# A change to a kernel

A Trainium2 kernel in Tile. Each change is traced through the code before it is run; then its result is given, and at the end why.

## The inputs

From the reference program:

~~~python
kernel_name = 'mk_xattn_ffn_d1_seqx_r4_1a9166'
~~~

The reference program's inputs, by name, type and shape:

~~~text
x: float32 [16, 100, 256]
ctx_768: float32 [16, 361, 192]
L0_xattn_Wq: float32 [256, 1024]
L0_xattn_Wkv: float32 [192, 2048]
L0_xattn_Wproj: float32 [1024, 256]
L0_xattn_bproj: float32 [256]
L0_ffn_router_w: float32 [7, 256]
L0_ffn_routing_bias: float32 [7]
L0_ffn_sw1: float32 [704, 256]
L0_ffn_sw2: float32 [256, 704]
L0_ffn_sw3: float32 [704, 256]
L0_ffn_ew1: float32 [7, 704, 256]
L0_ffn_ew2: float32 [7, 256, 704]
L0_ffn_ew3: float32 [7, 704, 256]
~~~

## The kernel

This version passes the check below. Lines that stand in the diff are not repeated here, as marked.

~~~python
from collections import deque
from contextlib import ExitStack
import concourse.bass as bass
import concourse.tile as tile
from concourse import mybir
# ... lines 6 to 11 stand in the diff
AF = mybir.ActivationFunctionType
ALU = mybir.AluOpType
AX = mybir.AxisListType
PSUM = bass.MemoryType.PSUM
B, LQ, C = 16, 100, 256
LKV, CTX = 361, 192
H, DK = 16, 64
I, E = 704, 7
P = 128
# ... lines 21 to 27 stand in the diff
NI = I // P
HALF = I - NI * P
GROUPS = ((0, 1, 2), (3, 4, 5), (6, 7, 8), (9, 10, 11, 12))
NS = (N - E) // P + E
IA = 3 * P
# ... lines 33 to 38 stand in the diff
    ctx: ExitStack,
    tc: tile.TileContext,
    x: bass.AP,
    ctxT: bass.AP,
    wq: bass.AP,
    wkv: bass.AP,
    wproj: bass.AP,
    bproj: bass.AP,
    rwT: bass.AP,
    rbias: bass.AP,
    w13: bass.AP,
    w2: bass.AP,
    wex: bass.AP,
    out: bass.AP,
):
    nc = tc.nc
    def rows(t):
# ... lines 56 to 61 stand in the diff
    coef = const.tile([P, NT], F32, name="coef")
    ident = const.tile([P, P], F32, name="ident")
    eps = const.tile([P, 1], F32, name="eps")
    rank = const.tile([P, E], F32, name="rank")
    rw_sb = const.tile([P, 2, E], F32, name="rw_sb")
    rb_sb = const.tile([P, E], F32, name="rb_sb")
    bp_sb = const.tile([P, C], F32, name="bp_sb")
    onehot = const.tile([P, NT + 1, E], F32, name="onehot")
    below = const.tile([P, P], F32, name="below")
    ones = const.tile([P, P], F32, name="ones")
    steps128 = const.tile([P, NT], F32, name="steps128")
    slot_no = const.tile([1, NS], F32, name="slot_no")
    tri = const.tile([P, E, E], F32, name="tri")
    entry = const.tile([P, NT, 2], I32, name="entry")
    slots = const.tile([P, NS, 2], I32, name="slots")
    empty = const.tile([P, NS, 2], I32, name="empty")
    place = const.tile([P, NT], U32, name="place")
    w_at = const.tile([1, NS], I32, name="w_at")
    w13_sb = const.tile([P, 2, 2 * I], F32, name="w13_sb")
    w2_sb = const.tile([P, NI + 1, C], F32, name="w2_sb")
# ... lines 82 to 96 stand in the diff
        nc.gpsimd.memset(rank[:, e : e + 1], float(E - e))
        nc.gpsimd.memset(tri[:, e, :], 0.0)
        if e:
            nc.gpsimd.memset(tri[:, e, :e], 1.0)
    for j in range(NT):
        nc.gpsimd.memset(steps128[:, j : j + 1], float(j * P))
    for j in range(NS):
        nc.gpsimd.memset(slot_no[:, j : j + 1], float(j))
    nc.gpsimd.memset(ones, 1.0)
    nc.gpsimd.memset(below, 1.0)
    nc.gpsimd.affine_select(below, below, [[1, P]], ALU.is_gt, 0.0, base=0, channel_multiplier=-1)
    nc.gpsimd.iota(entry[:, :, 0:1], [[P, NT], [0, 1]], base=0, channel_multiplier=1)
    nc.gpsimd.memset(empty[:, :, 0:1], N)
# ... lines 110 to 143 stand in the diff
                    lp[:, i, :], xT[:, k, ts(t, P)], rw_sb[:, k, :], start=(k == 0), stop=(k == 1)
                )
        def over_experts(a):
            return a[:, :n].unsqueeze(2).to_broadcast([P, n, E])
        lg = small.tile([P, 4, E], F32, name="lg")
        pr = small.tile([P, 4, E], F32, name="pr")
        eq = small.tile([P, 4, E], F32, name="eq")
        sat = small.tile([P, 4, E], F32, name="sat")
        top = small.tile([P, 4], F32, name="top")
        tw = small.tile([P, 4], F32, name="tw")
        bias = rb_sb.unsqueeze(1).to_broadcast([P, n, E])
        nc.vector.tensor_tensor(lg[:, :n], lp[:, :n], bias, ALU.add)
        nc.vector.tensor_scalar(lg[:, :n], lg[:, :n], -50.0, 50.0, ALU.max, ALU.min)
        nc.scalar.activation(pr[:, :n], lg[:, :n], AF.Exp, scale=-1.0)
        nc.vector.tensor_scalar(pr[:, :n], pr[:, :n], 1.0, None, ALU.add)
        nc.vector.reciprocal(pr[:, :n], pr[:, :n])
        nc.vector.tensor_reduce(top[:, :n], pr[:, :n], AX.X, ALU.max)
        nc.vector.tensor_tensor(eq[:, :n], pr[:, :n], over_experts(top), ALU.is_equal)
        nc.vector.tensor_scalar(sat[:, :n], lg[:, :n], 6.0, None, ALU.is_gt)
        nc.vector.tensor_tensor(sat[:, :n], sat[:, :n], eq[:, :n], ALU.mult)
        lmax = small.tile([P, 4], F32, name="lmax")
        nc.vector.tensor_reduce(lmax[:, :n], lg[:, :n], AX.X, ALU.max)
        nc.vector.tensor_tensor(eq[:, :n], lg[:, :n], over_experts(lmax), ALU.is_equal)
        nc.vector.tensor_tensor(eq[:, :n], eq[:, :n], sat[:, :n], ALU.max)
        nc.vector.tensor_tensor(
            eq[:, :n], eq[:, :n], rank.unsqueeze(1).to_broadcast([P, n, E]), ALU.mult
        )
        nc.vector.tensor_reduce(lmax[:, :n], eq[:, :n], AX.X, ALU.max)
        nc.vector.tensor_tensor(
            onehot[:, t0 : t0 + n, :], eq[:, :n], over_experts(lmax), ALU.is_equal
        )
        if tiles[-1] == NT - 1:
            nc.vector.memset(onehot[LAST:, NT - 1, :], 0.0)
        nc.vector.tensor_scalar(top[:, :n], top[:, :n], 1e-8, 1.0 - 1e-8, ALU.max, ALU.min)
        nc.vector.tensor_scalar(tw[:, :n], top[:, :n], 0.5, 1e-8, ALU.add, ALU.add)
        nc.vector.tensor_scalar(tw[:, :n], tw[:, :n], 0.5, 2.0, ALU.max, ALU.min)
        nc.vector.reciprocal(tw[:, :n], tw[:, :n])
        nc.vector.tensor_scalar(coef[:, t0 : t0 + n], tw[:, :n], 0.5, None, ALU.mult)
# ... lines 182 to 189 stand in the diff
                rp[:, t + 1 :, :],
                ones,
                onehot[:, t : t + 1, :].to_broadcast([P, NT - t, E]),
                start=False,
                stop=(t == NT - 1),
            )
        before = small.tile([P, NT + 1, E], F32, name="before", bufs=1)
        nc.vector.tensor_copy(before, rp)
        over = small.tile([P, E, NT], F32, name="over", bufs=1)
        nc.vector.tensor_tensor(
            over,
            before[:, NT, :].unsqueeze(2).to_broadcast([P, E, NT]),
            steps128.unsqueeze(1).to_broadcast([P, E, NT]),
            ALU.is_gt,
        )
        tiles_of = small.tile([P, E], F32, name="tiles_of", bufs=1)
        nc.vector.tensor_reduce(tiles_of, over, AX.X, ALU.add)
        low = small.tile([P, E, E], F32, name="low", bufs=1)
        nc.vector.tensor_tensor(low, tri, tiles_of.unsqueeze(1).to_broadcast([P, E, E]), ALU.mult)
        first = small.tile([P, E], F32, name="first", bufs=1)
        nc.vector.tensor_reduce(first, low, AX.X, ALU.add)
        at = small.tile([P, E], F32, name="at_e", bufs=1)
        nc.vector.tensor_scalar(at, first, float(P), None, ALU.mult)
        pos = small.tile([P, NT, E], F32, name="pos", bufs=1)
        nc.vector.tensor_tensor(
            pos, before[:, :NT, :], at.unsqueeze(1).to_broadcast([P, NT, E]), ALU.add
        )
        nc.vector.tensor_tensor(pos, pos, onehot[:, :NT, :], ALU.mult)
        posf = small.tile([P, NT], F32, name="posf", bufs=1)
        nc.vector.tensor_reduce(posf, pos, AX.X, ALU.add)
        nc.vector.tensor_copy(place, posf)
        for t in range(NT):
            r = rows(t)
            nc.gpsimd.indirect_dma_start(
                out=slots_d,
                out_offset=bass.IndirectOffsetOnAxis(ap=place[:r, t : t + 1], axis=0),
                in_=entry[:r, t, :],
                in_offset=None,
            )
        nc.sync.dma_start(slots, slots_d.rearrange("(k p) two -> p k two", p=P))
        past = small.tile([1, NS, E - 1], F32, name="past", bufs=1)
        nc.vector.tensor_tensor(
            past,
            slot_no.unsqueeze(2).to_broadcast([1, NS, E - 1]),
            first[:1, 1:].unsqueeze(1).to_broadcast([1, NS, E - 1]),
            ALU.is_ge,
        )
        exp = small.tile([1, NS], F32, name="exp", bufs=1)
        nc.vector.tensor_reduce(exp, past, AX.X, ALU.add)
# ... lines 239 to 283 stand in the diff
                        wq_sb[:, k, ts(c, P)],
                        xT[:, k, ts(g, QG * LQ)],
                        start=(k == 0),
                        stop=(k == 1),
                    )
                nc.vector.tensor_scalar(
# ... lines 290 to 396 stand in the diff
                )
            nc.vector.tensor_tensor(acc[:r, t, :], pp[:r, :C], acc[:r, t, :], ALU.add)
        def finished(b):
            work = []
            for t in range(NT):
                if b * LQ < min((t + 1) * P, N) <= (b + 1) * LQ:
# ... lines 403 to 448 stand in the diff
        nc.sync.dma_start(wex_sb[:, ts(e, WE)], wex[e])
    NG = 3
    xgs, bgs = [], []
    for i in range(NG):
        xgs.append(ew.tile([P, C], F32, name=f"xg{i}"))
        bgs.append(ew.tile([P, C], F32, name=f"bg{i}"))
        nc.gpsimd.memset(xgs[i], 0.0)
        nc.gpsimd.memset(bgs[i], 0.0)
    def hidden(g):
        n = sum(map(rows, g))
        hT = hs.tile([P, NI + 1, NB], F32, name="hT")
        def product(to, at):
            for k in range(2):
                nc.tensor.matmul(
                    to[:, :n],
                    w13_sb[:, k, ds(at, P)],
                    xT[:, k, ds(g[0] * P, n)],
                    start=(k == 0),
# ... lines 467 to 480 stand in the diff
        nc.vector.tensor_tensor(
            hT[P - HALF :, NI, :n], pa[P - HALF :, :n], s[P - HALF :, :n], ALU.mult
        )
        return hT
# ... lines 485 to 491 stand in the diff
                    y[:r, :C], hT[k, c, ds(i * P, r)], w2_sb[k, c, :], start=(c == 0), stop=(c == NI)
                )
            nc.vector.scalar_tensor_tensor(
# ... lines 495 to 505 stand in the diff
        down(*pending)
    hp = ctx.enter_context(tc.tile_pool(name="hp", bufs=2))
    def index(k):
        return bass.IndirectOffsetOnAxis(ap=slots.bitcast(U32)[:, k, 0:1], axis=0)
    def gather(k):
        xg, bg = xgs[k % NG], bgs[k % NG]
        for to, of in ((xg, xn_d), (bg, base_d)):
            nc.gpsimd.indirect_dma_start(
                out=to,
                out_offset=None,
                in_=of,
                in_offset=index(k),
                bounds_check=N - 1,
                oob_is_err=False,
# ... lines 520 to 526 stand in the diff
        nc.scalar.copy(xgT.rearrange("p k n -> p (k n)"), tr[:, : 2 * P])
# ... lines 528 to 535 stand in the diff
                    to[:, :n],
                    xgT[:, j, :],
                    wex_sb[:, ds(at + (j * 2 * I + w + o), n)],
                    start=(j == 0),
                    stop=(j == 1),
                )
        s = sp.tile([P, NB], F32, name="s")
        nc.scalar.activation(s[:, :n], pa[:, :n], AF.Silu)
# ... lines 544 to 556 stand in the diff
        nc.scalar.copy(hT[:, 3:NI, :].rearrange("p c n -> p (c n)"), tr[:, : 2 * P])
# ... lines 558 to 564 stand in the diff
                y[:, :C],
                hT[:r, c, :],
                wex_sb[:r, ds(at + (4 * I + c * C), C)],
                start=(c == 0),
                stop=(c == NI),
            )
        o = hp.tile([P, C], F32, name="o")
        nc.vector.scalar_tensor_tensor(
            o, y[:, :C], slots.bitcast(F32)[:, k, 1:2], bg, ALU.mult, ALU.add
        )
        nc.gpsimd.indirect_dma_start(
            out=out,
            out_offset=index(k),
            in_=o,
            in_offset=None,
            bounds_check=N - 1,
            oob_is_err=False,
        )
    bg = gather(0)
    xgT = turn(0)
    last = None
    for k in range(NS):
        at = nc.tensor.value_load(w_at[:, k : k + 1], min_val=0, max_val=(E - 1) * WE)
        h = hp.tile([P, I], F32, name="h")
        half(k, xgT, at, 0, h)
        if k + 1 < NS:
            bg1 = gather(k + 1)
            xgT1 = turn(k + 1)
        if last is not None:
            hT = turn_hidden(last[2])
        half(k, xgT, at, 1, h)
        if last is not None:
            finish(last[0], last[1], hT, last[3])
        last = (k, at, h, bg)
        if k + 1 < NS:
            bg, xgT = bg1, xgT1
    finish(last[0], last[1], turn_hidden(last[2]), last[3])
def kernel(**inputs):
    import numpy as np
    import concourse.bacc as bacc
    from concourse.bass_utils import run_bass_kernel_spmd
    a = {k.replace("L0_xattn_", "").replace("L0_ffn_", ""): np.asarray(v) for k, v in inputs.items()}
# ... lines 607 to 621 stand in the diff
        "rbias": a["routing_bias"].reshape(1, E),
        "w13": np.concatenate([w1[0], w3[0][:, NI * P :], w3[0][:, : NI * P]], axis=1),
        "w2": w2[0],
        "wex": np.concatenate([w13e, w2e], axis=2),
    }
    arrays = {f"in_{k}": np.ascontiguousarray(v) for k, v in arrays.items()}
    nc = bacc.Bacc("TRN2", target_bir_lowering=False, num_devices=1)
    args = [
        nc.dram_tensor(k, v.shape, mybir.dt.from_np(v.dtype), kind="ExternalInput").ap()
        for k, v in arrays.items()
    ]
    args.append(nc.dram_tensor("out_x", (N, C), F32, kind="ExternalOutput").ap())
    with tile.TileContext(nc) as tc:
        xattn_moe(tc, *args)
    r = run_bass_kernel_spmd(nc, [arrays], core_ids=[0])
    return r.results[0]["out_x"].reshape(B, LQ, C)
~~~

## The check

Each version is built for the chip and then run in the instruction-level simulator with its race detector on. The run must end, and the outputs must be finite and agree with the reference within bounds. A version can fail by a data race, a semaphore race, a deadlock, NaN or inf, wrong values, a read of memory that it has not written, or a refusal by the build. The simulator fills memory that was never written with NaN and refuses most reads of bytes that still belong to an earlier tile. Tile gives a tile its slot at its first write; tiles of one tag take their slots in the order in which the code first writes them, while other ready work may be reordered; a deadlock over slots is found when the kernel is built. The race detector takes semaphore waits and drains, with what follows from them, as order. Queue order serves between TensorE's matmuls and transposes, except in the row-tile case below; on another engine it does not order a compute instruction's write after an earlier compute instruction's read, whatever the distance. It also counts as data races, when nothing orders them, two engines on one PSUM bank and 32-partition quadrant, reads included; two matmuls from different row tiles of one tiling mode into one bank and quadrant; and two Pool instructions in which different Q7 cores both read or both write the same 16 partitions, the cores being counted from each operand's start partition. A wait on an engine's compute instruction covers its earlier compute instructions. Most reads of SBUF or PSUM bytes last written under another tensor's name are refused, padding included.

## Change 1, to the kernel above

~~~diff
--- before.py
+++ after.py
@@ -6,6 +6,7 @@
 from concourse._compat import with_exitstack
 from concourse.bass import ds, ts
 from concourse.masks import make_identity
+PE = mybir.EngineType.PE
 F32 = mybir.dt.float32
 I32 = mybir.dt.int32
 U32 = mybir.dt.uint32
@@ -21,7 +22,7 @@
 N = B * LQ
 NT = (N + P - 1) // P
 LAST = N - (NT - 1) * P
-KP = CTX // 2
+DR = 64
 NJ, JC = 3, 121
 LP = NJ * JC
 NCH = H * DK // P
@@ -33,6 +34,7 @@
 IB = I - IA
 WE = 2 * 2 * I + (NI + 1) * C
 QG = 2
+HG = 4
 EPS = 1e-5
 @with_exitstack
 def xattn_moe(
@@ -56,6 +58,7 @@
         return P if t < NT - 1 else LAST
     const = ctx.enter_context(tc.tile_pool(name="const", bufs=1))
     small = ctx.enter_context(tc.tile_pool(name="small", bufs=2))
+    ps = ctx.enter_context(tc.tile_pool(name="ps", bufs=2, space=PSUM))
     dram = ctx.enter_context(tc.tile_pool(name="dram", bufs=1, space=bass.MemoryType.DRAM))
     acc = const.tile([P, NT, C], F32, name="acc")
     xT = const.tile([P, 2, NT * P], F32, name="xT")
@@ -82,15 +85,20 @@
     xn_d = dram.tile([N, C], F32, name="xn_d")
     base_d = dram.tile([N, C], F32, name="base_d")
     slots_d = dram.tile([NS * P, 2], I32, name="slots_d")
+    def bank():
+        return ps.tile([P, 512], F32, tag="mm", name="mm", bufs=4)
+    def banks():
+        return ps.tile([P, 2, 512], F32, tag="two", name="two", bufs=2)
     nc.gpsimd.memset(acc[LAST:, NT - 1, :], 0.0)
-    for g in GROUPS:
+    def load_x(g):
         full = [t for t in g if t < NT - 1]
         t0, n = full[0], len(full)
         nc.sync.dma_start(
             acc[:, t0 : t0 + n, :],
             x[t0 * P : (t0 + n) * P, :].rearrange("(t p) c -> p t c", p=P),
         )
-    nc.sync.dma_start(acc[:LAST, NT - 1, :], x[(NT - 1) * P :, :])
+        if g[-1] == NT - 1:
+            nc.sync.dma_start(acc[:LAST, NT - 1, :], x[(NT - 1) * P :, :])
     make_identity(nc, ident)
     nc.gpsimd.memset(eps, EPS)
     for e in range(E):
@@ -110,34 +118,49 @@
     nc.gpsimd.memset(empty[:, :, 1:2], 0)
     nc.gpsimd.memset(onehot[:, NT, :], 0.0)
     nc.sync.dma_start(slots_d.rearrange("(k p) two -> p k two", p=P), empty)
-    def layer_norm(tiles, ps, keep=False):
-        t0, n = tiles[0], len(tiles)
+    def layer_norm(tiles, keep=False):
+        n = len(tiles)
         mv = small.tile([P, 4, 2], F32, name="mv")
         rstd = small.tile([P, 4], F32, name="rstd")
-        for i, t in enumerate(tiles):
-            st = small.tile([P, 6], F32, name="st")
-            nc.vector.bn_stats(st, acc[:, t, :])
-            nc.vector.bn_aggr(mv[:, i, :], st)
-        nc.scalar.activation(rstd[:, :n], mv[:, :n, 1], AF.Sqrt, bias=eps)
-        nc.vector.reciprocal(rstd[:, :n], rstd[:, :n])
-        for i, t in enumerate(tiles):
-            xn = small.tile([P, C], F32, name="xn", bufs=4)
-            nc.vector.tensor_scalar(
-                xn, acc[:, t, :], mv[:, i, 0:1], rstd[:, i : i + 1], ALU.subtract, ALU.mult
-            )
-            if keep:
-                nc.sync.dma_start(xn_d[t * P : t * P + rows(t), :], xn[: rows(t), :])
-            tr = ps.tile([P, 2, P], F32, tag="tr", name="tr_ln", bufs=2)
-            for k in range(2):
-                nc.tensor.transpose(tr[:, k, :], xn[:, ts(k, P)], ident)
-            nc.scalar.copy(xT[:, :, ts(t, P)], tr)
+        xns = []
+        def normalise():
+            for i, t in enumerate(tiles):
+                st = small.tile([P, 6], F32, name="st")
+                nc.vector.bn_stats(st, acc[:, t, :])
+                nc.vector.bn_aggr(mv[:, i, :], st)
+            nc.scalar.activation(rstd[:, :n], mv[:, :n, 1], AF.Sqrt, bias=eps)
+            nc.vector.reciprocal(rstd[:, :n], rstd[:, :n])
+            for i, t in enumerate(tiles):
+                xn = small.tile([P, C], F32, name="xn", bufs=4)
+                nc.vector.tensor_scalar(
+                    xn, acc[:, t, :], mv[:, i, 0:1], rstd[:, i : i + 1], ALU.subtract, ALU.mult
+                )
+                if keep:
+                    nc.sync.dma_start(xn_d[t * P : t * P + rows(t), :], xn[: rows(t), :])
+                else:
+                    nc.gpsimd.tensor_tensor(acc[:, t, :], acc[:, t, :], bp_sb, ALU.add)
+                xns.append(xn)
+        def turn():
+            for i in range(0, n, 2):
+                tr = bank()
+                m = min(2, n - i)
+                for o in range(m):
+                    for k in range(2):
+                        nc.tensor.transpose(
+                            tr[:, ds((k * m + o) * P, P)], xns[i + o][:, ts(k, P)], ident
+                        )
+                nc.scalar.copy(
+                    xT[:, :, ds(tiles[i] * P, m * P)],
+                    tr[:, : 2 * m * P].rearrange("p (k n) -> p k n", k=2),
+                )
+        return normalise, turn
     def load_shared():
         nc.sync.dma_start(w13_sb, w13.rearrange("(k p) i -> p k i", p=P))
         nc.sync.dma_start(w2_sb[:, :NI, :], w2[: NI * P].rearrange("(i p) c -> p i c", p=P))
         nc.sync.dma_start(w2_sb[P - HALF :, NI, :], w2[NI * P :])
-    def router(tiles, ps):
+    def router(tiles):
         t0, n = tiles[0], len(tiles)
-        lp = ps.tile([P, 4, E], F32, tag="pj", name="lp", bufs=2)
+        lp = bank()[:, : 4 * E].rearrange("p (t e) -> p t e", e=E)
         for i, t in enumerate(tiles):
             for k in range(2):
                 nc.tensor.matmul(
@@ -182,8 +205,8 @@
         nc.vector.tensor_tensor(
             entry.bitcast(F32)[:, t0 : t0 + n, 1], top[:, :n], tw[:, :n], ALU.mult
         )
-    def sort_tokens(ps):
-        rp = ps.tile([P, NT + 1, E], F32, tag="sort", name="rp", bufs=1)
+    def sort_tokens():
+        rp = bank()[:, : (NT + 1) * E].rearrange("p (t e) -> p t e", e=E)
         nc.tensor.matmul(rp, below, onehot, start=True, stop=False)
         for t in range(NT):
             nc.tensor.matmul(
@@ -239,45 +262,45 @@
         nc.vector.tensor_scalar(exp, exp, float(WE), None, ALU.mult)
         nc.vector.tensor_copy(w_at, exp)
     with ExitStack() as attn:
+        attn.enter_context(tc.manual_schedule(engines={PE}))
         aw = attn.enter_context(tc.tile_pool(name="aw", bufs=1))
         ap2 = attn.enter_context(tc.tile_pool(name="ap2", bufs=2))
         ap3 = attn.enter_context(tc.tile_pool(name="ap3", bufs=3))
-        ps = attn.enter_context(tc.tile_pool(name="ps_a", bufs=2, space=PSUM))
         wq_sb = aw.tile([P, 2, H * DK], F32, name="wq_sb")
-        wkv_sb = aw.tile([KP, 2, 2 * H * DK], F32, name="wkv_sb")
+        wkv_sb = aw.tile([P, 2, 2 * H * DK], F32, name="wkv_sb")
         wp_sb = aw.tile([P, NCH, C], F32, name="wp_sb")
         def load_ctx(b):
-            cT = ap3.tile([KP, 2, LP], F32, name="cT")
-            nc.sync.dma_start(cT, ctxT[b].rearrange("(k p) n -> p k n", p=KP))
+            cT = ap2.tile([P, 2, LP], F32, name="cT")
+            nc.sync.dma_start(cT, ctxT[b].rearrange("(k p) n -> p k n", p=P))
             return cT
         wq_r = wq.rearrange("(k p) m -> p k m", p=P)
-        wkv_r = wkv.rearrange("(k p) m -> p k m", p=KP)
-        nc.sync.dma_start(wq_sb, wq_r)
+        wkv_r = wkv.rearrange("(k p) m -> p k m", p=P)
+        load_x(GROUPS[0])
+        for i in range(2):
+            nc.sync.dma_start(wq_sb[:, :, ts(i, 512)], wq_r[:, :, ts(i, 512)])
         cTs = {0: load_ctx(0)}
-        nc.sync.dma_start(wkv_sb[:, :, : H * DK], wkv_r[:, :, : H * DK])
-        nc.sync.dma_start(wkv_sb[:, :, H * DK :], wkv_r[:, :, H * DK :])
+        for i in range(4):
+            nc.sync.dma_start(wkv_sb[:, :, ts(i, 512)], wkv_r[:, :, ts(i, 512)])
+        nc.sync.dma_start(bp_sb, bproj.to_broadcast([P, C]))
+        for g in GROUPS[1:]:
+            load_x(g)
         cTs[1] = load_ctx(1)
-        nc.sync.dma_start(bp_sb, bproj.to_broadcast([P, C]))
         nc.sync.dma_start(rb_sb, rbias.to_broadcast([P, E]))
         nc.sync.dma_start(rw_sb, rwT.rearrange("(k p) e -> p k e", p=P))
         nc.sync.dma_start(wp_sb, wproj.rearrange("(m p) c -> p m c", p=P))
         load_shared()
-        for g in GROUPS:
-            layer_norm(g, ps)
-            for t in g:
-                nc.gpsimd.tensor_tensor(acc[:, t, :], acc[:, t, :], bp_sb, ALU.add)
-        NA = 4
+        NA = 2 * HG
         ats = []
         for i in range(NA):
             at = aw.tile([LQ, LP], F32, name=f"at{i}")
             nc.gpsimd.memset(at[:, LKV:], 0.0)
             ats.append(at)
-        qTs, kTs, vs, sums, nms, ress, resTs = {}, {}, {}, {}, {}, {}, {}
+        qTs, kTs, vs, resTs = {}, {}, {}, {}
         def q_units(g):
             qT = ap2.tile([P, NCH, QG * LQ], F32, name="qT")
             qTs[g] = qT
             def unit(c):
-                pq = ps.tile([P, 512], F32, tag="pj", name="pq")
+                pq = bank()
                 for k in range(2):
                     nc.tensor.matmul(
                         pq[:, : QG * LQ],
@@ -290,107 +313,116 @@
                     qT[:, c, :], pq[:, : QG * LQ], DK**-0.5, None, ALU.mult
                 )
             return [lambda c=c: unit(c) for c in range(NCH)]
-        def kv_units(b):
+        def kv_pairs(b):
             cT = cTs.pop(b)
             kT = ap2.tile([P, NCH, LKV], F32, name="kT")
             v = ap2.tile([JC, NJ, H * DK], F32, name="v")
             kTs[b], vs[b] = kT, v
-            def unit_k(c):
-                pk = ps.tile([P, 512], F32, tag="pj", name="pk")
-                for k in range(2):
+            lo, hi = slice(0, DR), slice(DR, P)
+            def key(c):
+                return LKV, P, lambda r, k: (wkv_sb[r, k, ts(c, P)], cT[r, k, :LKV])
+            def value(j, m):
+                return 512, JC, lambda r, k: (
+                    cT[r, k, ts(j, JC)],
+                    wkv_sb[r, k, ds(H * DK + m * 512, 512)],
+                )
+            def pair(one, two, put):
+                to = []
+                def part(i, what, r, k, n):
+                    width, height, operands = what
                     nc.tensor.matmul(
-                        pk[:, :LKV],
-                        wkv_sb[:, k, ts(c, P)],
-                        cT[:, k, :LKV],
-                        start=(k == 0),
-                        stop=(k == 1),
+                        to[i][:height, :width], *operands(r, k), start=(n == 0), stop=(n == 2)
                     )
-                nc.scalar.copy(kT[:, c, :], pk[:, :LKV])
-            def unit_v(j, m):
-                pv = ps.tile([P, 512], F32, tag="pj", name="pv")
-                for k in range(2):
-                    nc.tensor.matmul(
-                        pv[:JC, :],
-                        cT[:, k, ts(j, JC)],
-                        wkv_sb[:, k, ds(H * DK + m * 512, 512)],
-                        start=(k == 0),
-                        stop=(k == 1),
-                    )
-                if (j + m) % 2:
-                    nc.scalar.copy(v[:, j, ts(m, 512)], pv[:JC, :])
-                else:
-                    nc.vector.tensor_copy(v[:, j, ts(m, 512)], pv[:JC, :])
-            units = [lambda c=c: unit_k(c) for c in range(NCH)]
-            return units + [lambda j=j, m=m: unit_v(j, m) for j in range(NJ) for m in range(2)]
-        def scores(b, h):
-            if h == 0:
-                sums[b] = ap2.tile([LQ, H], F32, name="sums", tag="sums", bufs=3)
-                nms[b] = ap2.tile([LQ, H], F32, name="nms", tag="nms", bufs=3)
-            r = slice((h % 2) * DK, (h % 2 + 1) * DK)
-            sc = ps.tile([LQ, LKV], F32, tag="sc", name="sc", bufs=3)
-            nc.tensor.matmul(
-                sc,
-                qTs[b // QG][r, h // 2, ts(b % QG, LQ)],
-                kTs[b][r, h // 2, :],
-                start=True,
-                stop=True,
-            )
-            nm = nms[b][:, h : h + 1]
-            nc.vector.tensor_reduce(nm, sc, AX.X, ALU.max, negate=True)
-            nc.scalar.activation(
-                ats[(b * H + h) % NA][:, :LKV], sc, AF.Exp, bias=nm, accum_out=sums[b][:, h : h + 1]
-            )
+                def first():
+                    to.extend((bank(), bank()))
+                    part(0, one, lo, 0, 0)
+                    part(1, two, hi, 0, 0)
+                def rest():
+                    part(1, two, lo, 0, 1)
+                    part(0, one, hi, 0, 1)
+                    part(1, two, lo, 1, 2)
+                    part(0, one, hi, 1, 2)
+                    put(*to)
+                return first, rest
+            def put_keys(c, one, two):
+                nc.scalar.copy(kT[:, c, :], one[:, :LKV])
+                nc.scalar.copy(kT[:, c + 1, :], two[:, :LKV])
+            def put_values(j, one, two):
+                nc.scalar.copy(v[:, j, :512], one[:JC, :])
+                nc.vector.tensor_copy(v[:, j, 512:], two[:JC, :])
+            return [
+                pair(key(c), key(c + 1), lambda one, two, c=c: put_keys(c, one, two))
+                for c in range(0, NCH, 2)
+            ] + [
+                pair(value(j, 0), value(j, 1), lambda one, two, j=j: put_values(j, one, two))
+                for j in range(NJ)
+            ]
+        def scores(b, c):
+            sc = banks()
+            for o in range(2):
+                r = ts(o, DK)
+                nc.tensor.matmul(
+                    sc[:LQ, o, :LKV],
+                    qTs[b // QG][r, c, ts(b % QG, LQ)],
+                    kTs[b][r, c, :],
+                    start=True,
+                    stop=True,
+                )
+            nm = ap2.tile([LQ, 2], F32, name="nm")
+            sums = ap2.tile([LQ, 2], F32, name="sums")
+            nc.vector.tensor_reduce(nm, sc[:LQ, :, :LKV], AX.X, ALU.max, negate=True)
+            for o in range(2):
+                nc.scalar.activation(
+                    ats[(2 * c + o) % NA][:, :LKV],
+                    sc[:LQ, o, :LKV],
+                    AF.Exp,
+                    bias=nm[:, o : o + 1],
+                    accum_out=sums[:, o : o + 1],
+                )
+            nc.vector.reciprocal(sums, sums)
+            for o in range(2):
+                at = ats[(2 * c + o) % NA]
+                nc.gpsimd.tensor_scalar(
+                    at[:, :LKV], at[:, :LKV], sums[:, o : o + 1], None, ALU.mult
+                )
         aTs = {}
         def transposes(b, h):
-            at = ats[(b * H + h) % NA]
-            tr = ps.tile([JC, NJ, LQ], F32, tag="tr", name="tr_at")
+            at = ats[h % NA]
+            tr = bank()
             for j in range(NJ):
-                nc.tensor.transpose(tr[:, j, :], at[:, ts(j, JC)], ident[:LQ, :LQ])
-            aT = ap3.tile([JC, NJ, LQ], F32, name="aT")
-            nc.vector.tensor_copy(aT, tr)
+                nc.tensor.transpose(tr[:JC, ts(j, LQ)], at[:, ts(j, JC)], ident[:LQ, :LQ])
+            aT = ap2.tile([JC, NJ, LQ], F32, name="aT", bufs=2 * HG)
+            nc.vector.tensor_copy(aT.rearrange("p j n -> p (j n)"), tr[:JC, : NJ * LQ])
             aTs[b, h] = aT
-        avs = {}
-        HH = H // 2
-        def values(b, h):
-            f, i = divmod(h, HH)
-            if i == 0:
-                avs[b] = ps.tile([LQ, HH, DK], F32, tag="av", name="av", bufs=1)
-            aT = aTs.pop((b, h))
-            for j in range(NJ):
-                nc.tensor.matmul(
-                    avs[b][:, i, :],
-                    aT[:, j, :],
-                    vs[b][:, j, ts(h, DK)],
-                    start=(j == 0),
-                    stop=(j == NJ - 1),
-                )
-            if i == HH - 1:
-                rs = ap2.tile([LQ, HH], F32, name="rs")
-                nc.vector.reciprocal(rs, sums[b][:, ts(f, HH)])
-                res = ap2.tile([LQ, HH, DK], F32, name="res")
-                nc.vector.tensor_tensor(
-                    res, avs[b], rs.unsqueeze(2).to_broadcast([LQ, HH, DK]), ALU.mult
-                )
-                ress[b, f] = res
-        def heads_T(b, f):
-            res = ress.pop((b, f)).rearrange("p h d -> p (h d)")
-            tr = ps.tile([P, NCH // 2, LQ], F32, tag="tr", name="tr_res")
-            for c in range(NCH // 2):
-                nc.tensor.transpose(tr[:, c, :], res[:, ts(c, P)], ident[:LQ, :LQ])
+        def values(b, g):
+            n2 = HG // 2
+            av = bank()[:, : n2 * LQ].rearrange("p (i n) -> p i n", n=LQ)
+            for i in range(n2):
+                c = g * n2 + i
+                pair = [aTs.pop((b, 2 * c + o)) for o in range(2)]
+                for j in range(NJ):
+                    for o in range(2):
+                        nc.tensor.matmul(
+                            av[ts(o, DK), i, :],
+                            vs[b][:, j, ds((2 * c + o) * DK, DK)],
+                            pair[o][:, j, :],
+                            start=(j == 0),
+                            stop=(j == NJ - 1),
+                        )
             at = b * LQ
             while at < (b + 1) * LQ:
                 t = at // P
                 n = min((t + 1) * P, (b + 1) * LQ) - at
                 if t not in resTs:
-                    resTs[t] = ap3.tile([P, NCH, P], F32, name="resT")
+                    resTs[t] = ap2.tile([P, NCH, P], F32, name="resT")
                 nc.scalar.copy(
-                    resTs[t][:, ts(f, NCH // 2), ds(at - t * P, n)], tr[:, :, ds(at - b * LQ, n)]
+                    resTs[t][:, ts(g, n2), ds(at - t * P, n)], av[:, :, ds(at - b * LQ, n)]
                 )
                 at += n
         def project(t):
             r = rows(t)
             resT = resTs.pop(t)
-            pp = ps.tile([P, 512], F32, tag="pj", name="pp")
+            pp = bank()
             for c in range(NCH):
                 nc.tensor.matmul(
                     pp[:r, :C], resT[:, c, :r], wp_sb[:, c, :], start=(c == 0), stop=(c == NCH - 1)
@@ -403,46 +435,65 @@
                     work.append(lambda t=t: project(t))
                     for g in GROUPS:
                         if t == g[-1]:
-                            work.append(lambda g=g: layer_norm(g, ps, keep=True))
-                            work.append(lambda g=g: router(g, ps))
+                            work.extend(layer_norm(g, keep=True))
+                            work.append(lambda g=g: router(g))
             return work
-        for u in q_units(0) + kv_units(0):
+        late = deque()
+        for g in GROUPS:
+            late.extend(layer_norm(g))
+        for _ in range(2):
+            late.popleft()()
+        for u in q_units(0):
             u()
-        steps = [(b, h) for b in range(B) for h in range(H)]
-        fill, done, late = [], 0, deque()
-        for s in range(len(steps) + 3):
+        pairs = kv_pairs(0)
+        for i in range(0, len(pairs), 2):
+            for part in range(2):
+                for p in pairs[i : i + 2]:
+                    p[part]()
+        SP = H // HG
+        steps = [(b, g) for b in range(B) for g in range(SP)]
+        for s in range(len(steps) + 2):
+            units = []
             if s < len(steps):
-                b, h = steps[s]
-                if h == 0:
-                    fill, done = [], 0
+                b, g = steps[s]
+                if g == 0:
+                    pairs, qs = [], []
                     if b + 2 < B:
                         cTs[b + 2] = load_ctx(b + 2)
                     if b + 1 < B:
-                        fill = kv_units(b + 1)
+                        pairs = kv_pairs(b + 1)
                         if (b + 1) % QG == 0:
-                            fill = q_units((b + 1) // QG) + fill
-                scores(b, h)
-                upto = -(-len(fill) * (h + 1) // H)
-                for u in fill[done:upto]:
-                    u()
-                done = upto
+                            qs = q_units((b + 1) // QG)
+                for i in range(2):
+                    p = pairs.pop(0) if pairs else None
+                    if p:
+                        p[0]()
+                    scores(b, g * HG // 2 + i)
+                    if p:
+                        p[1]()
+                take = -(-len(qs) // (SP - g))
+                units, qs = qs[:take], qs[take:]
+            if 2 <= s:
+                values(*steps[s - 2])
+                if steps[s - 2][1] == SP - 1:
+                    late.extend(finished(steps[s - 2][0]))
             if late:
-                late.popleft()()
+                units.append(late.popleft())
+            turns = []
             if 1 <= s <= len(steps):
-                transposes(*steps[s - 1])
-            if 2 <= s <= len(steps) + 1:
-                b, h = steps[s - 2]
-                values(b, h)
-                if h % HH == HH - 1:
-                    late.append(lambda b=b, f=h // HH: heads_T(b, f))
-                if h == H - 1:
-                    late.extend(finished(b))
-        while late:
+                b1, g1 = steps[s - 1]
+                turns = [lambda h=h: transposes(b1, h) for h in range(g1 * HG, (g1 + 1) * HG)]
+            for i in range(max(len(units), len(turns))):
+                if i < len(turns):
+                    turns[i]()
+                if i < len(units):
+                    units[i]()
+        while len(late) > 3:
             late.popleft()()
     ew = ctx.enter_context(tc.tile_pool(name="ew", bufs=1))
     xp = ctx.enter_context(tc.tile_pool(name="xp", bufs=2))
     sp = ctx.enter_context(tc.tile_pool(name="sp", bufs=3))
-    ps = ctx.enter_context(tc.tile_pool(name="ps_f", bufs=2, space=PSUM))
+    ctx.enter_context(tc.manual_schedule(engines={PE}))
     NB = max(sum(map(rows, g)) for g in GROUPS)
     wex_sb = ew.tile([P, E * WE], F32, name="wex_sb")
     for e in range(E):
@@ -467,14 +518,14 @@
                     stop=(k == 1),
                 )
         for i in range(NI):
-            pa = ps.tile([P, 512], F32, name="pa")
-            pb = ps.tile([P, 512], F32, name="pb")
+            both = banks()
+            pa, pb = both[:, 0, :], both[:, 1, :]
             product(pa, i * P)
             product(pb, I + HALF + i * P)
             s = sp.tile([P, NB], F32, name="s")
             nc.scalar.activation(s[:, :n], pa[:, :n], AF.Silu)
             nc.vector.tensor_tensor(hT[:, i, :n], pb[:, :n], s[:, :n], ALU.mult)
-        pa = ps.tile([P, 512], F32, name="pa")
+        pa = banks()[:, 0, :]
         product(pa, NI * P)
         s = sp.tile([P, NB], F32, name="s")
         nc.scalar.activation(s[P - HALF :, :n], pa[:HALF, :n], AF.Silu)
@@ -485,7 +536,7 @@
     def down(g, hT):
         for i, t in enumerate(g):
             r = rows(t)
-            y = ps.tile([P, 512], F32, name="y", bufs=1)
+            y = bank()
             for c in range(NI + 1):
                 k = slice(0, P) if c < NI else slice(P - HALF, P)
                 nc.tensor.matmul(
@@ -495,11 +546,14 @@
                 acc[:r, t, :], y[:r, :C], coef[:r, t : t + 1], acc[:r, t, :], ALU.mult, ALU.add
             )
             nc.sync.dma_start(base_d[t * P : t * P + r, :], acc[:r, t, :])
-    sort_tokens(ps)
     with tc.tile_pool(name="hs", bufs=2) as hs:
         pending = None
         for g in GROUPS:
             hT = hidden(g)
+            if late:
+                late.popleft()()
+                if not late:
+                    sort_tokens()
             if pending is not None:
                 down(*pending)
             pending = (g, hT)
@@ -520,7 +574,7 @@
             )
         return bg
     def turn(k):
-        tr = ps.tile([P, 512], F32, name="tr")
+        tr = bank()
         for j in range(2):
             nc.tensor.transpose(tr[:, ts(j, P)], xgs[k % NG][:, ts(j, P)], ident)
         xgT = xp.tile([P, 2, P], F32, name="xgT")
@@ -528,8 +582,8 @@
         return xgT
     def half(k, xgT, at, part, h):
         o, n = (0, IA) if part == 0 else (IA, IB)
-        pa = ps.tile([P, 512], F32, name="pa")
-        pb = ps.tile([P, 512], F32, name="pb")
+        both = banks()
+        pa, pb = both[:, 0, :], both[:, 1, :]
         for to, w in ((pa, 0), (pb, I)):
             for j in range(2):
                 nc.tensor.matmul(
@@ -544,13 +598,13 @@
         nc.vector.tensor_tensor(h[:, ds(o, n)], pb[:, :n], s[:, :n], ALU.mult)
     def turn_hidden(h):
         hT = hp.tile([P, NI + 1, P], F32, name="hgT")
-        tr = ps.tile([P, 512], F32, name="tr")
+        tr = bank()
         for c in range(3):
             nc.tensor.transpose(tr[:, ts(c, P)], h[:, ts(c, P)], ident)
         nc.vector.tensor_copy(
             hT[:, :3, :].rearrange("p c n -> p (c n)"), tr[:, : 3 * P]
         )
-        tr = ps.tile([P, 512], F32, name="tr")
+        tr = bank()
         for c in range(2):
             nc.tensor.transpose(tr[:, ts(c, P)], h[:, ts(3 + c, P)], ident)
         nc.tensor.transpose(tr[:HALF, ts(2, P)], h[:, NI * P :], ident)
@@ -558,7 +612,7 @@
         nc.scalar.copy(hT[:HALF, NI, :], tr[:HALF, ts(2, P)])
         return hT
     def finish(k, at, hT, bg):
-        y = ps.tile([P, 512], F32, name="y", bufs=1)
+        y = bank()
         for c in range(NI + 1):
             r = P if c < NI else HALF
             nc.tensor.matmul(
@@ -607,15 +661,18 @@
     w1 = np.concatenate([a["sw1"][None], a["ew1"]]).transpose(0, 2, 1)
     w3 = np.concatenate([a["sw3"][None], a["ew3"]]).transpose(0, 2, 1)
     w2 = np.concatenate([a["sw2"][None], a["ew2"]]).transpose(0, 2, 1)
+    ctxT = a["ctx_768"].transpose(0, 2, 1)
     w13e = np.concatenate([w1[1:], w3[1:]], axis=2).reshape(E, 2, P, 2 * I)
     w13e = w13e.transpose(0, 2, 1, 3).reshape(E, P, 4 * I)
     w2e = np.pad(w2[1:], ((0, 0), (0, P - HALF), (0, 0))).reshape(E, NI + 1, P, C)
     w2e = w2e.transpose(0, 2, 1, 3).reshape(E, P, (NI + 1) * C)
     arrays = {
         "x": a["x"].reshape(N, C),
-        "ctxT": np.pad(a["ctx_768"].transpose(0, 2, 1), ((0, 0), (0, 0), (0, LP - LKV))),
+        "ctxT": np.pad(
+            np.concatenate([ctxT, ctxT[:, P:]], axis=1), ((0, 0), (0, 0), (0, LP - LKV))
+        ),
         "wq": a["Wq"],
-        "wkv": a["Wkv"],
+        "wkv": np.concatenate([a["Wkv"], a["Wkv"][P:]]),
         "wproj": a["Wproj"],
         "bproj": a["bproj"].reshape(1, C),
         "rwT": a["router_w"].T,
~~~

### Trace

1. Hunks in order.
- Constants: `PE`, `DR = 64` for `KP`, `HG = 4`.
- One PSUM pool `ps`: tag `mm` (1 bank × 4) and tag `two` (2 banks × 2).
- `load_x(g)` defers the loads of `acc`.
- `layer_norm` splits into `normalise` and `turn`; the `bp_sb` add moves inside.
- `router` and `sort_tokens` take views of `bank()`.
- Attention: `tc.manual_schedule(engines={PE})`; `wkv_sb` and `cT` go to 128 partitions; `cT` moves to `ap2`; `NA = 8`.
- `kv_pairs`: three 64-row matmuls per output, on slices `lo` and `hi`.
- `scores`: two heads in `banks()`, normalised on GpSimd.
- `transposes`, `values`, `project`: `bank()`; `aT` has 8 slots; `resT` moves to `ap2`.
- New step loop over (b, g); three items stay in `late`.
- FFN: `bank()`/`banks()`; leftovers and `sort_tokens` run inside the `hidden` loop.
- Host: rows 128..191 of `ctxT` and `Wkv` are appended a second time.

2. PSUM space: 4 × 1 + 2 × 2 = 8 banks, exactly the 8 that exist. Views: `lp` 28 columns, `rp` 14 × 7 = 98, `tr` in `turn` up to 2·2·128 = 512, `av` 200, transposes 300. All fit one bank. SBUF growth is in the attention scope (`wkv_sb` 16 KiB per partition as before, eight `at` of 1452 B) and is small.

3. Is the contraction over 192 complete? After the host change, k=0 holds rows 0..127; k=1 holds rows 128..191 on both `lo` and `hi`. `to[0]` receives (lo,0), (hi,0), (hi,1): rows 0..63, 64..127, 128..191. `to[1]` receives (hi,0), (lo,0), (lo,1): the same set. `start=(n == 0)` falls on the first write of each bank. The arithmetic is right.

4. Are those matmuls ordered within a bank? `lo` operands start at partition 0 and `hi` operands at partition 64, both 64 rows. The Trainium skill, "TensorE: Matmul & The Clock Gate", states that the row tile follows the operands' start partition, so these are two row tiles of one mode.
- `to[0]`: `part(0, one, lo, 0, 0)` in `first`, then `part(0, one, hi, 0, 1)` in `rest`.
- `to[1]`: `part(1, two, hi, 0, 0)`, then `part(1, two, lo, 0, 1)`.
- Both write `[:height, :width]`, 128 × 361 for keys, so all four quadrants and the same columns.

The Trainium skill, "PSUM — Partial Sum Buffer", states that different row tiles cannot access one bank at once and that software must synchronise them. Tile gives these TensorE instructions queue order only, and the check does not accept queue order between row tiles of one tiling mode in one bank and quadrant.

5. Does a wait lie between `first` and `rest`? Prologue, i=0: the order is p0.first, p1.first, p0.rest, p1.rest.
- p1.first may wait for two `mm` slots. Those were released by the VectorE scaling of q units, which waited on q matmuls issued before p0.first. That covers nothing of p0.first.
- Its operands come from DMAs that wait on no TensorE instruction.
- p0.rest writes tiles that already hold their slots and reads DMA-loaded data.
- At i=6 only one pair remains, and `rest` follows `first` directly.

In the main loop `scores` sits between `p[0]()` and `p[1]()`. It waits for a `two` slot freed by the Exp of scores issued before `first`, and for `kT`/`qT` copies of earlier work. No printed line makes TensorE wait on completion of `first`. Distance in the queue is not an order for the detector. The lo-then-hi writes into `to[0]` are unordered, from batch 0's first key pair onward.

6. `scores`: o=0 (rows 0..63) writes bank 0 of `sc`, o=1 (rows 64..127) writes bank 1. Different banks close this one. The VectorE reduce reads both banks; the Exp needs `nm` and therefore follows it. GpSimd touches only `at` and `sums`, both SBUF from partition 0, which is legal and keeps cores on their own partitions.

7. `values`: the o=0 and o=1 groups interleave in one bank, on partitions 0..63 and 64..127, so their zero regions are separate quadrants. Both have operands from partition 0, 121 rows, so they are column tiles. Group i=1 starts after i=0 has stopped; its `start` clears bits, not data. `resT[:, c]` gets head 2c on the low half and 2c+1 on the high half, matching `wp_sb`. `put_values` reads `one` on ScalarE and `two` on VectorE, separate banks.

8. Slots under program order on PE.
- `mm`: at most four live, in the prologue's two pairs.
- `ats`: step s writes heads 4g..4g+3 mod 8, while the turns of step s−1 read the other four.
- `aT`: `values(s-2)` pops four before four new ones are written, within 8.
- `kT[b+1]` is first written at s=4b; `kT[b-1]` was last read at 4b−1.
- `v[b+1]` is first written at s=4b+2 (four key pairs come first); `v[b-1]` is last read at 4b+1.
- `cT[b+2]` is loaded at s=4b; `cT[b]` was consumed during batch b−1.
- `mv`/`rstd` get slots at first write, so four early `tile()` calls cost nothing. `xn` needs at most 4, freed by `turn` in the next step.

9. `resT` with two slots. The six first-norm items drain at s=0..5. `finished(1)` at s=9 gives tile 0, projected at once; tile 2 opens at s=10. `finished(3)` at s=17 gives four items for s=17..20, and `finished(4)` gives none (512 > 500). A batch adds at most four items until b=15, so each `project` runs in the step that queues it. At s=65 five items arrive: `project(11)` runs, the `while` runs `project(12)`, three remain. No cycle appears.

10. Readers of `xT`. `q_units(0)` needs tokens 0..199, group 0, turned in the prologue. `q_units(1)` at s=4 needs tiles 1..3; group 1 is turned at s=1. The second norm of group 0 overwrites tiles 0..2 at s=19; `q_units(1)` finished at s=7, and `q_units(2)` reads tokens from 400. In the FFN, normalise, turn and router follow `hidden` of groups 0, 1, 2; `hidden` of group 3 comes after the turn, `sort_tokens` after the last router, and the last `down` after `coef`. `bp_sb` is loaded before the first `normalise`. These reads all have their writers.

11. Nothing printed shows `manual_schedule` adding semaphores between matmuls.

12. Weighing. Space, values, slots and first writes close. The one fault is that of steps 4 and 5: writes from two 64-row tiles into one bank and quadrant with queue order alone. It is present on every schedule and is met in the prologue's first key pair. The run is expected to stop there with a PSUM data race; a pass would need a TensorE-to-TensorE wait that no printed line provides.

Verdict before the run: it fails with a data race (chance of passing: 20 in 100).

### Result

The version failed with a data race.

~~~text
PsumBankConflict: PSUM bank conflict (core 0): PE WRITE(mm_283) and the earlier PE WRITE(mm_283) both use PSUM bank 1, partitions 0-31, and nothing orders them: the earlier instruction is PE instruction #24 and engine PE is only synchronized with PE instructions through #22. PSUM collision: two Tensor Engine matmuls from different row tiles (stationary operands at SBUF partitions 64 and 0, tiling mode 64x128) write the same PSUM bank quadrant (partitions 0-127 and 0-127) without ordering. The PE array runs different row tiles of one tiling mode concurrently; on trn2 this is NRT error 1004 (PSUM_COLLISION) at 4 or more fp32 columns per matmul and silently wrong sums at 1-2 columns.
Prior Instruction I-285 :  PE Matmult wait:S[DVE_49]>=16 out=[dt.float32@mm_283_set:[[512, 128], [1, 361]]] in=[dt.float32@cT_174_set+46464:[[726, 64], [1, 361]], dt.float32@wkv_sb_169_set+262272:[[4096, 64], [1, 128]]] start_tensor_calc=True stop_tensor_calc=False tile_size=(64, 128) tile_position=(64, 0) 
Current Instruction I-290 :  PE Matmult out=[dt.float32@mm_283_set:[[512, 128], [1, 361]]] in=[dt.float32@cT_174_set:[[726, 64], [1, 361]], dt.float32@wkv_sb_169_set+128:[[4096, 64], [1, 128]]] start_tensor_calc=False stop_tensor_calc=False tile_size=(64, 128) tile_position=(0, 0) 
~~~

## Trying a fix

Step 4 found this fault. In `mm_283`, the first key pair's `to[1]`, I-285 is `part(1, two, hi, 0, 0)` and I-290 `part(1, two, lo, 0, 1)`; PE is synchronised only through #22. A repair must keep each bank to one row tile of the 64-row mode.

~~~diff
--- before.py
+++ after.py
@@ -319,5 +319,5 @@
             v = ap2.tile([JC, NJ, H * DK], F32, name="v")
             kTs[b], vs[b] = kT, v
-            lo, hi = slice(0, DR), slice(DR, P)
+            full, lo, hi = slice(0, P), slice(0, DR), slice(DR, P)
             def key(c):
                 return LKV, P, lambda r, k: (wkv_sb[r, k, ts(c, P)], cT[r, k, :LKV])
@@ -329,18 +329,16 @@
             def pair(one, two, put):
                 to = []
-                def part(i, what, r, k, n):
+                def part(i, what, r, k):
                     width, height, operands = what
                     nc.tensor.matmul(
-                        to[i][:height, :width], *operands(r, k), start=(n == 0), stop=(n == 2)
+                        to[i][:height, :width], *operands(r, k), start=(k == 0), stop=(k == 1)
                     )
                 def first():
                     to.extend((bank(), bank()))
-                    part(0, one, lo, 0, 0)
-                    part(1, two, hi, 0, 0)
+                    part(0, one, full, 0)
+                    part(1, two, full, 0)
                 def rest():
-                    part(1, two, lo, 0, 1)
-                    part(0, one, hi, 0, 1)
-                    part(1, two, lo, 1, 2)
-                    part(0, one, hi, 1, 2)
+                    part(0, one, lo, 1)
+                    part(1, two, hi, 1)
                     put(*to)
                 return first, rest
~~~

Each bank gets one 128-row matmul over context rows 0..127, then one 64-row matmul over 128..191: `lo` for `one`, `hi` for `two`. The two 64-row tiles never share a bank, and the remaining pair stays on separate row tiles. `down` and `finish` already accumulate 128 rows, then 64, in one bank. Slot counts and memory are unchanged. The remaining risk is a later fault that the early stop hid. Chance of passing: 82 in 100.

The patched version passed the check.

The run bears out that each bank may take a 128-row matmul and then a 64-row one in queue order; it was not run on a chip. The patch cures the fault. It gives up the 64-row pairing for rows 0..127 and keeps it for 128..191. "Must keep each bank to one row tile" is too strong: a wait would serve. "Never share a bank" holds within a pair; slots are reused, behind waits.

## Why change 1 failed

The rule comes from the message and from the Trainium skill, "PSUM — Partial Sum Buffer", which agree: matmuls from different row tiles of one tiling mode into one bank and quadrant need a wait or an explicit drain between them. The earlier kernel needed none: it contracted 96 rows at a time from partition 0, so one row tile wrote each key or value bank.

A chip would be harmed (not run): the skill page reports error 1004 from 4 fp32 columns up. The reported pair has two matmuls between its writes, but the prologue's seventh pair issues them back to back, 512 columns wide.

The trace in hindsight. Steps 4 and 5 decided it, by the right cause. Step 5 closes on the "lo-then-hi writes into `to[0]`"; those are unordered too, but the message reports `to[1]`, hi then lo, which step 4 listed and which comes first in `rest`. "Through #22" bears out step 5's reading of the slot waits. Step 11's doubt is settled for this pair: I-290 carries no wait under `manual_schedule`. Step 2 formed no SBUF total. The build accepted the space. No second fault showed, and the patched version keeps the code of steps 6 and 7.

To carry over. When a contraction is split into matmuls whose operands start at different partitions (0 and 64), list the row tile of every matmul that writes each PSUM bank. One bank and 32-partition quadrant written from two row tiles of one tiling mode needs a wait that covers the earlier matmul, or an explicit drain; other matmuls placed between them are not by themselves an order.
